# A change to a kernel

A Trainium2 kernel in Tile for eight cores. Each change is traced through the code before it is run; then its result is given, and at the end why.

## The inputs

From the reference program:

~~~python
kernel_name = 'mk_conv_seq_d1_conv_nchw256_124839'
_drawn_inputs = setup_float32
def setup_float32(seed: int = 0):
    np.random.seed(seed)
    _w = jnp.asarray
    def _rec_inputs():
        import jax
        import jax.numpy as jnp
        _gk = jax.random.key(0)
        x = 7.22e-05 + 1 * jax.random.normal(jax.random.fold_in(_gk, 1), (32, 256, 32, 32), jnp.float32)
        return x
    x = _rec_inputs()
    def _L0_conv_setup():
        import jax, jax.numpy as jnp
        import numpy as np
        EPS = 1e-05
        GROUPS = 8
        def group_norm(x, w, b):
            B, C, H, W = x.shape
            xg = x.reshape(B, GROUPS, C // GROUPS, H, W)
            mu = xg.mean(axis=(2, 3, 4), keepdims=True)
            var = xg.var(axis=(2, 3, 4), keepdims=True)
            xn = ((xg - mu) * jax.lax.rsqrt(var + EPS)).reshape(B, C, H, W)
            return xn * w[None, :, None, None] + b[None, :, None, None]
        key = jax.random.key(0)
        ks = jax.random.split(key, 6)
        B, C, H, W = (32, 256, 32, 32)
        x = jax.random.normal(ks[0], (B, C, H, W), dtype=jnp.float32)
        norm_w = jnp.ones((C,), dtype=jnp.float32)
        norm_b = jnp.zeros((C,), dtype=jnp.float32)
        qkv_w = jax.random.normal(ks[1], (3 * C, C), dtype=jnp.float32) * C ** (-0.5)
        proj_w = jax.random.normal(ks[2], (C, C), dtype=jnp.float32) * C ** (-0.5)
        proj_b = jnp.zeros((C,), dtype=jnp.float32)
        return {'x': x, 'norm_w': norm_w, 'norm_b': norm_b, 'qkv_w': qkv_w, 'proj_w': proj_w, 'proj_b': proj_b}
    _L0_conv_all = _L0_conv_setup()
    _L0_conv_in = {k: v for k, v in _L0_conv_all.items() if k in ('norm_w', 'norm_b', 'qkv_w', 'proj_w', 'proj_b', )}
    del _L0_conv_all
    return {
        "x": x,
        "L0_conv_norm_w": _L0_conv_in["norm_w"],
        "L0_conv_norm_b": _L0_conv_in["norm_b"],
        "L0_conv_qkv_w": _L0_conv_in["qkv_w"],
        "L0_conv_proj_w": _L0_conv_in["proj_w"],
        "L0_conv_proj_b": _L0_conv_in["proj_b"],
    }
def setup_float32(seed=0):
    import zlib
    import numpy as np
    out = dict(_drawn_inputs(seed))
    spreads = {'L0_conv_norm_w': (1.0, 0.2), 'L0_conv_norm_b': (0.0, 0.1), 'L0_conv_proj_b': (0.0, 0.1)}
    factors = {}
    for name, (base, spread) in spreads.items():
        noise = np.random.default_rng([zlib.crc32(name.encode()), seed]).standard_normal(out[name].shape)
        drawn = base * np.exp(spread * noise) if base else spread * noise
        out[name] = jnp.asarray(drawn.astype(out[name].dtype))
    for name, factor in factors.items():
        out[name] = (out[name] * factor).astype(out[name].dtype)
    return out
def setup_inputs():
    return {k: jnp.asarray(v).astype(jnp.bfloat16) for k, v in setup_float32(0).items()}
~~~

## The kernel

This version passes the check below.

~~~python
import concourse.bass as bass
import concourse.tile as tile
from concourse import mybir
from concourse.kernels.custom_comms.operand import get_peer_info
from concourse.kernels.custom_comms.mesh import tile_mesh_allgather_device
from concourse.libnrt import ArmIdentity
BF16 = mybir.dt.bfloat16
F32 = mybir.dt.float32
I32 = mybir.dt.int32
ALU = mybir.AluOpType
ACT = mybir.ActivationFunctionType
ENG = mybir.EngineType
AX = mybir.AxisListType
NCORES = 8
C = 256
N = 1024
NIMG = 4
NH = 2
HN = N // NH
CT = 2
MT = N // 128
NS = MT // 2
EPS = 1e-5
SPLIT = (4, 5, 6, 7, 8, 9)
Z_HI = 2.0 ** 60
Z_LO = 2.0 ** -60
def input_shard_spec():
    return {"x": (("core_a", "core_b", "hbm"), None, None, None)}
def _phys_of_logical():
    return {ArmIdentity(k, n=128).logical: ArmIdentity(k, n=128).pa for k in range(128)}
def kernel(tc, ins, outs):
    nc = tc.nc
    x, out = ins["x"], outs[0]
    xv = x.rearrange("b (t p) h w -> b p t (h w)", p=128)
    xd = x.rearrange("b (t p) h w -> b t p (h w)", p=128)
    ov = out.rearrange("b (t p) h w -> b p t (h w)", p=128)
    orv = out.rearrange("(r i) (t p) h w -> i t p r (h w)", p=128, i=NIMG)
    phys = _phys_of_logical()
    blocks = [(i, h, 0, HN) for i in range(NIMG - 1) for h in range(NH)]
    blocks += [(NIMG - 1, h, q0, HN // 2) for h in range(NH) for q0 in (0, HN // 2)]
    NB = len(blocks)
    chunks = [(b, 0, CT) for b in range(NB) if b not in SPLIT]
    chunks += [(b, c2, 1) for b in SPLIT for c2 in range(CT)]
    chunks.sort()
    chunk_of = {(b, c0 + cn - 1): k for k, (b, c0, cn) in enumerate(chunks)}
    with (
        tc.sbuf_pool(name="const", bufs=1) as const,
        tc.sbuf_pool(name="xs", bufs=NIMG) as xs,
        tc.sbuf_pool(name="work", bufs=2) as work,
        tc.sbuf_pool(name="small", bufs=2) as small,
        tc.psum_pool(name="ps_s", bufs=2) as ps_s,
        tc.psum_pool(name="ps_o", bufs=2) as ps_o,
        tc.psum_pool(name="ps_g", bufs=2) as ps_g,
    ):
        recv = const.tile([128, NCORES - 1, NIMG, NH, CT, HN], BF16, name="recv")
        every = const.tile([128, NCORES, 1], F32, name="every")
        bad = const.tile([128, 1], F32, name="bad")
        with (
            tc.collective(
                replica_groups=[list(range(NCORES))], shared_outs=[recv[:], every[:]],
                sems=len(chunks) + 2
            ) as cc,
            tc.manual_schedule(engines={ENG.PE, ENG.DVE, ENG.Activation, ENG.SP, ENG.Pool}),
        ):
            xt = [xs.tile([128, NH, CT, HN], BF16, name="xt") for _ in range(NIMG)]
            wqkv = const.tile([128, 6, C], BF16, name="wqkv")
            wqkv_v = ins["L0_conv_qkv_w"].rearrange("(t p) c -> p t c", p=128)
            wp = const.tile([128, CT, C], BF16, name="wp")
            vecs = const.tile([128, 3, CT], BF16, name="vecs")
            def load_x(eng, i, h):
                eng.dma_start(out=xt[i][:, h], in_=xv[i][:, :, h * HN:(h + 1) * HN])
            nc.scalar.preload_act_table_set("natural_log_exp_and_others")
            for h in range(NH):
                for ct in range(CT):
                    nc.sync.dma_start(out=xt[0][:, h, ct], in_=xv[0][:, ct, h * HN:(h + 1) * HN])
            nc.sync.dma_start(out=wqkv[:, 0:4, :], in_=wqkv_v[:, 0:4, :])
            for k, nm in enumerate(("L0_conv_norm_w", "L0_conv_norm_b", "L0_conv_proj_b")):
                nc.sync.dma_start(
                    out=vecs[:, k, :], in_=ins[nm].rearrange("(t p) -> p t", p=128))
            nc.sync.dma_start(
                out=wp[:], in_=ins["L0_conv_proj_w"].rearrange("(t p) c -> p t c", p=128))
            nc.sync.dma_start(out=wqkv[:, 4:6, :], in_=wqkv_v[:, 4:6, :])
            for i in range(1, NIMG):
                for h in range(NH):
                    load_x(nc.sync, i, h)
            ones = const.tile([128, 512], BF16, name="ones")
            nc.vector.memset(ones[:], 1.0)
            ident = const.tile([128, 128], BF16, name="ident")
            nc.gpsimd.memset(ident[:], 0.0)
            nc.gpsimd.affine_select(
                out=ident[:], in_=ident[:], compare_op=ALU.not_equal, fill=1.0, base=0,
                pattern=[[-1, 128]], channel_multiplier=1)
            gmat = const.tile([128, 128], F32, name="gmat")
            nc.vector.memset(gmat[:], 0.0)
            for g in range(4):
                nc.vector.memset(gmat[32 * g:32 * g + 32, 32 * g:32 * g + 32], 1.0 / 64.0)
            mhalf = const.tile([128, CT], F32, name="mhalf")
            nc.vector.memset(mhalf[:], -0.5)
            zlim = const.tile([128, 2], F32, name="zlim")
            nc.gpsimd.memset(zlim[:, 0:1], -Z_HI)
            nc.gpsimd.memset(zlim[:, 1:2], Z_LO)
            eps = const.tile([128, 1], F32, name="eps")
            nc.gpsimd.memset(eps[:], EPS)
            vecf = const.tile([128, 3, CT], F32, name="vecf")
            def warm(k):
                ps = ps_s.tile([128, 2, HN], F32, name="s")
                for _ in range(k):
                    nc.tensor.matmul(ps[:, 0, :], ones[:, :128], ones[:], start=True, stop=True)
            hs, gs, vs, norms = {}, {}, {}, {}
            def norm_stats(i, h, cts=range(CT)):
                if i not in norms:
                    norms[i] = {"st": small.tile([128, NH, CT, 6], F32, name="st"),
                                "mv": small.tile([128, NH, CT, 2], F32, name="mv")}
                for ct in cts:
                    nc.vector.bn_stats(norms[i]["st"][:, h, ct, :], xt[i][:, h, ct, :])
            def norm_stats_act(i, h, ct):
                mv = norms[i]["mv"]
                junk = small.tile([128, HN], BF16, name="junk")
                nc.scalar.activation(junk[:], xt[i][:, h, ct, :], ACT.Square, scale=HN ** -0.5,
                                     accum_out=mv[:, h, ct, 1:2])
                nc.scalar.activation(junk[:], xt[i][:, h, ct, :], ACT.Identity, scale=1.0 / HN,
                                     accum_out=mv[:, h, ct, 0:1])
            def norm_aggr(h, ct):
                nc.vector.bn_aggr(norms[0]["mv"][:, h, ct], norms[0]["st"][:, h, ct])
            def norm_second(h, ct):
                mv = norms[0]["mv"][:, h, ct]
                nc.vector.scalar_tensor_tensor(mv[:, 1:2], mv[:, 0:1], mv[:, 0:1], mv[:, 1:2],
                                               ALU.mult, ALU.add)
            def norm_pre(i, eng):
                st = norms[i]["st"][:].rearrange("p h t s -> p (h t) s")
                mv = norms[i]["mv"][:].rearrange("p h t s -> p (h t) s")
                for k in range(NH * CT):
                    nc.vector.bn_aggr(mv[:, k, :], st[:, k])
                sq = small.tile([128, NH * CT], F32, name="sq")
                eng.tensor_tensor(sq[:], mv[:, :, 0], mv[:, :, 0], ALU.mult)
                eng.tensor_tensor(mv[:, :, 1], mv[:, :, 1], sq[:], ALU.add)
                mv = norms[i]["mv"]
                eng.tensor_tensor(mv[:, 0], mv[:, 0], mv[:, 1], ALU.add)
            def norm_mm(i, halves=1):
                ps = ps_g.tile([128, CT, 2], F32, name="ps")
                for h in range(halves):
                    nc.tensor.matmul(ps[:].rearrange("p t s -> p (t s)"), gmat[:],
                                     norms[i]["mv"][:, h].rearrange("p t s -> p (t s)"),
                                     start=h == 0, stop=h == halves - 1)
                norms[i]["ps"] = ps
            def norm_post(i, eng):
                gm = small.tile([128, CT, 2], F32, name="gm")
                nc.scalar.copy(gm[:], norms[i]["ps"][:])
                var = small.tile([128, CT], F32, name="var")
                eng.tensor_tensor(var[:], gm[:, :, 0], gm[:, :, 0], ALU.mult)
                eng.tensor_tensor(var[:], gm[:, :, 1], var[:], ALU.subtract)
                eng.tensor_scalar(var[:], var[:], 0.0, EPS, ALU.max, ALU.add)
                rstd = small.tile([128, CT], F32, name="rstd")
                nc.gpsimd.tensor_tensor(rstd[:], var[:], mhalf[:], ALU.pow)
                ab = small.tile([128, 2, CT], F32, name="ab")
                eng.tensor_tensor(ab[:, 0], rstd[:], vecf[:, 0], ALU.mult)
                eng.tensor_tensor(ab[:, 1], gm[:, :, 0], ab[:, 0], ALU.mult)
                eng.tensor_tensor(ab[:, 1], vecf[:, 1], ab[:, 1], ALU.subtract)
                norms[i]["ab"] = ab
                hs[i] = work.tile([128, CT, N], BF16, name="h_sb")
            def norm_post_first():
                gp = norms[0]["ps"]
                var = small.tile([128, CT], F32, name="var")
                sq = small.tile([128, CT], F32, name="sqm")
                nc.scalar.activation(sq[:], gp[:, :, 0], ACT.Square)
                nc.vector.tensor_tensor(var[:], gp[:, :, 1], sq[:], ALU.subtract)
                nc.vector.tensor_scalar(var[:], var[:], 0.0, None, ALU.max)
                lnv = small.tile([128, CT], F32, name="lnv")
                nc.scalar.activation(lnv[:], var[:], ACT.Ln, bias=eps[:])
                rstd = small.tile([128, CT], F32, name="rstd")
                nc.scalar.activation(rstd[:], lnv[:], ACT.Exp, scale=-0.5)
                mw = small.tile([128, CT], F32, name="mw")
                nc.vector.scalar_tensor_tensor(mw[:], gp[:, :, 0], -1.0, vecf[:, 0], ALU.mult,
                                               ALU.mult)
                nc.vector.tensor_copy(msb[:].rearrange("p t c -> p (t c)"), mps[:])
                ab = small.tile([128, 2, CT], F32, name="ab")
                nc.vector.tensor_tensor(ab[:, 0], rstd[:], vecf[:, 0], ALU.mult)
                for ct in range(CT):
                    nc.vector.scalar_tensor_tensor(
                        ab[:, 1, ct:ct + 1], mw[:, ct:ct + 1], rstd[:, ct:ct + 1],
                        vecf[:, 1, ct:ct + 1], ALU.mult, ALU.add)
                norms[0]["ab"] = ab
                hs[0] = work.tile([128, CT, N], BF16, name="h_sb")
            def norm_apply(i, ct, halves, on_act=False):
                ab = norms[i]["ab"]
                h0, h1 = halves
                o = hs[i][:, ct, h0 * HN:h1 * HN].rearrange("p (h n) -> p h n", h=h1 - h0)
                if on_act:
                    nc.scalar.activation(o, xt[i][:, h0:h1, ct, :], ACT.Identity,
                                         scale=ab[:, 0, ct:ct + 1], bias=ab[:, 1, ct:ct + 1])
                else:
                    nc.vector.tensor_scalar(o, xt[i][:, h0:h1, ct, :], ab[:, 0, ct:ct + 1],
                                            ab[:, 1, ct:ct + 1], ALU.mult, ALU.add)
            def gproj(i, k, evac, spare=False):
                if k == 0:
                    gs[i] = work.tile([128, CT, N], BF16, name="g_sb")
                h, c2 = divmod(k, CT)
                ps = (ps_o.tile([128, 512], F32, name="po") if spare else
                      ps_g.tile([128, 512], F32, name="ps"))
                for ct in range(CT):
                    nc.tensor.matmul(ps[:], msb[:, ct, c2 * 128:(c2 + 1) * 128],
                                     hs[i][:, ct, h * HN:(h + 1) * HN],
                                     start=ct == 0, stop=ct == 1)
                evac(gs[i][:, c2, h * HN:(h + 1) * HN], ps[:])
            def vproj(i, k, evac):
                if k == 0:
                    vs[i] = work.tile([128, MT, C], BF16, name="v_sb")
                ps = ps_g.tile([128, 512], F32, name="ps")
                for q in range(2):
                    mt = 2 * k + q
                    for ct in range(CT):
                        nc.tensor.matmul(ps[:, q * C:(q + 1) * C],
                                         hs[i][:, ct, mt * 128:(mt + 1) * 128],
                                         wvp[:, ct, :], start=ct == 0, stop=ct == 1)
                evac(vs[i][:, 2 * k:2 * k + 2, :].rearrange("p m c -> p (m c)"), ps[:])
            pts, pss, rzs, pzs, pos = {}, {}, {}, {}, {}
            def cols(b):
                i, h, q0, w = blocks[b]
                return i, h, slice(q0, q0 + w), w, 1024 // w
            def wide(dt, k, w, size, name):
                t = work.tile([128, size], dt, name=name)
                return t[:, :k * w].rearrange("p (k w) -> p k w", w=w)
            def scores(b, j):
                i, h, qs, w, kt = cols(b)
                if j == 0:
                    pts[b] = wide(BF16, MT, w, MT * HN, "pt")
                pt = pts[b]
                ps = ps_s.tile([128, kt, w], F32, name="s")
                for k in range(kt):
                    mt = kt * j + k
                    for ct in range(CT):
                        nc.tensor.matmul(ps[:, k, :], hs[i][:, ct, mt * 128:(mt + 1) * 128],
                                         gs[i][:, ct, h * HN + qs.start:h * HN + qs.stop],
                                         start=ct == 0, stop=ct == 1)
                nc.scalar.activation(pt[:, kt * j:kt * (j + 1), :], ps[:], ACT.Exp,
                                     scale=C ** -0.5)
            def tree(b, kt, name="s1"):
                while kt > 1:
                    kt //= 2
                    w = cols(b)[3]
                    s1 = wide(BF16, kt, w, HN, name)
                    nc.vector.tensor_tensor(s1[:], pss[b][:, 0:kt], pss[b][:, kt:2 * kt], ALU.add)
                    pss[b] = s1
            def keysum(b, j):
                w, kt = cols(b)[3:]
                pt = pts[b]
                if kt == NS:
                    first = pss.get(b)
                    pss[b] = pt[:, kt * j:kt * (j + 1)]
                    tree(b, kt, "s0" if j == 0 else "s1")
                    if j == 1:
                        both = wide(BF16, 1, w, w, "s2")
                        nc.vector.tensor_tensor(both, first[:], pss[b][:], ALU.add)
                        pss[b] = both
                    return
                if j == 1:
                    pss[b] = wide(BF16, kt, w, N, "sm")
                    nc.vector.tensor_tensor(pss[b][:], pt[:, 0:kt], pt[:, kt:2 * kt], ALU.add)
                elif j > 1:
                    nc.vector.tensor_tensor(pss[b][:], pss[b][:], pt[:, kt * j:kt * (j + 1)],
                                            ALU.add)
                if kt * (j + 1) == MT:
                    tree(b, kt)
            zbad = const.tile([128, NB, 2], F32, name="zbad")
            def zcheck(b):
                pz = pzs[b]
                for k in range(2):
                    junk = small.tile([128, HN], BF16, name="zjunk")
                    nc.scalar.activation(junk[:, :pz.shape[-1]], pz[:], ACT.Relu,
                                         scale=1.0 - 2.0 * k, bias=zlim[:, k:k + 1],
                                         accum_out=zbad[:, b, k:k + 1])
            def zsum(b, more=(), check=True):
                w = cols(b)[3]
                pz = ps_g.tile([128, w], F32, name="ps")
                parts = [pss[b][:, 0], *more]
                for k, part in enumerate(parts):
                    nc.tensor.matmul(pz[:], ones[:, :128], part, start=k == 0,
                                     stop=k == len(parts) - 1)
                lz = wide(F32, 1, w, HN, "lz")[:, 0]
                nc.scalar.activation(lz, pz[:], ACT.Ln)
                rz = wide(F32, 1, w, HN, "rz")[:, 0]
                nc.scalar.activation(rz, lz, ACT.Exp, scale=-1.0)
                rzs[b] = rz
                pzs[b] = pz
                if check:
                    zcheck(b)
            def pv(b, c2, m0, m1):
                i, h, qs, w, kt = cols(b)
                if m0 == 0:
                    pos[b, c2] = ps_o.tile([128, w], F32, name="po")
                for mt in range(m0, m1):
                    nc.tensor.matmul(pos[b, c2][:], vs[i][:, mt, c2 * 128:(c2 + 1) * 128],
                                     pts[b][:, mt, :], start=mt == 0, stop=mt == MT - 1)
            def finish(b, c2, eng=nc.vector):
                i, h, qs, w, kt = cols(b)
                t = wide(F32, 1, w, HN, "t")[:, 0]
                nc.vector.tensor_tensor(t, pos[b, c2][:], rzs[b], ALU.mult)
                o = xt[i][:, h, c2, qs]
                if b < NB - 2:
                    eng.scalar_tensor_tensor(o, t, vecf[:, 2, c2:c2 + 1], o, ALU.add, ALU.add)
                else:
                    eng.tensor_tensor(o, t, xpb[:, c2, qs], ALU.add)
                if (b, c2) in chunk_of:
                    send(chunk_of[b, c2])
            def own_store(b, c2):
                i, h, qs, w, kt = cols(b)
                nc.scalar.dma_start(out=ov[i][:, c2, h * HN + qs.start:h * HN + qs.stop],
                                    in_=xt[i][:, h, c2, qs])
            sent = cc.sems[len(chunks) + 1]
            def sends_done():
                for arm in tc.SwitchCoreId([ENG.Pool], n=128):
                    rank = arm.logical % NCORES
                    if rank != 0:
                        p = get_peer_info(arm.pa, phys[arm.logical - rank])
                        cc.wait_inc(sent, len(chunks) * bin(p.peer_dma_mask).count("1"),
                                    acquire_for_writing=[t[:] for t in xt], block_collective=True)
            def send(k):
                b, c0, cn = chunks[k]
                i, h, qs, w, kt = cols(b)
                cs = slice(c0, c0 + cn)
                for arm in tc.SwitchCoreId([ENG.Pool, ENG.SP], n=128):
                    rank = arm.logical % NCORES
                    dst = phys[arm.logical - rank]
                    if rank != 0:
                        p = get_peer_info(arm.pa, dst)
                        cc.remote_dma(
                            recv[:, rank - 1, i, h, cs, qs], xt[i][:, h, cs, qs], remote_sem=cc.sems[k],
                            local_sem=sent, pid=p.peer_pid, routing_id=p.peer_routing_id,
                            dma_engine_mask=p.peer_dma_mask)
                    else:
                        inc = sum(
                            bin(get_peer_info(phys[arm.logical + r], dst).peer_dma_mask).count("1")
                            for r in range(1, NCORES))
                        if k == 0:
                            cc.wait_entry_barrier(synchronizes=[])
                        ohs = slice(h * HN + qs.start, h * HN + qs.stop)
                        if b < NB - 2:
                            nc.sync.dma_start(out=ov[i][:, cs, ohs], in_=xt[i][:, h, cs, qs])
                        cc.wait_inc(cc.sems[k], inc, acquire=[recv[:, :, i, h, cs, qs]])
                        for c2 in range(c0, c0 + cn):
                            nc.sync.dma_start(out=orv[i, c2][:, 1:, ohs],
                                              in_=recv[:, :, i, h, c2, qs])
            act_evac = nc.scalar.copy
            dve_evac = nc.vector.tensor_copy
            warm(9)
            norm_stats(0, 0, (0,))
            norm_stats_act(0, 0, 1)
            norm_aggr(0, 0)
            norm_stats(0, 1, (0,))
            norm_second(0, 0)
            norm_stats(0, 1, (1,))
            norm_aggr(1, 0)
            norm_aggr(1, 1)
            norm_second(1, 0)
            norm_second(1, 1)
            norm_mm(0, NH)
            msb = const.tile([128, CT, C], BF16, name="msb")
            mps = ps_o.tile([128, 512], F32, name="po")
            for ct in range(CT):
                for ot in range(CT):
                    nc.tensor.matmul(mps[:, ct * C:(ct + 1) * C],
                                     wqkv[:, ot, ct * 128:(ct + 1) * 128],
                                     wqkv[:, 2 + ot, :], start=ot == 0, stop=ot == 1)
            nc.vector.tensor_copy(vecf[:], vecs[:])
            norm_post_first()
            wpt = const.tile([128, CT, C], BF16, name="wpt")
            pt_ = ps_g.tile([128, 1024], BF16, name="ps")
            for ot in range(CT):
                for c2 in range(CT):
                    nc.tensor.transpose(pt_[:, (2 * ot + c2) * 128:(2 * ot + c2 + 1) * 128],
                                        wp[:, c2, ot * 128:(ot + 1) * 128], ident[:])
            nc.scalar.copy(wpt[:].rearrange("p t c -> p (t c)"), pt_[:, :512])
            warm(5)
            norm_apply(0, 0, (0, 1))
            norm_apply(0, 1, (0, 1))
            norm_apply(0, 0, (1, 2), on_act=True)
            norm_apply(0, 1, (1, 2))
            for k in range(2):
                gproj(0, k, act_evac if k % 2 else dve_evac)
            wvp = const.tile([128, CT, C], BF16, name="wvp")
            ps = ps_o.tile([128, 512], F32, name="po")
            for ct in range(CT):
                for ot in range(CT):
                    nc.tensor.matmul(ps[:, ct * C:(ct + 1) * C],
                                     wqkv[:, 4 + ot, ct * 128:(ct + 1) * 128],
                                     wpt[:, ot, :], start=ot == 0, stop=ot == 1)
            nc.scalar.copy(wvp[:].rearrange("p t c -> p (t c)"), ps[:])
            for k in range(2, 4):
                gproj(0, k, act_evac if k % 2 else dve_evac, spare=k > 2)
            xpb = const.tile([128, CT, HN], F32, name="xpb")
            for b in range(NB - 1):
                i, h, qs, w, kt = cols(b)
                ns = MT // kt
                nxt = i + 1
                first = h == 0 and qs.start == 0
                for j in range(ns):
                    scores(b, j)
                    if first and nxt < NIMG and j == (2 if b == 0 else 0):
                        norm_mm(nxt)
                        norm_post(nxt, nc.gpsimd)
                    s0, s1 = 4 * j // ns, 4 * (j + 1) // ns
                    for s in range(s0, s1):
                        if first:
                            vproj(i, s, act_evac)
                        elif nxt < NIMG:
                            for k in ((), (0,), (1,), (2, 3))[s] if b == 1 else (s,):
                                gproj(nxt, k, act_evac)
                        if b > 0:
                            c2, q = divmod(s, 2)
                            late = blocks[b - 1][3] < HN
                            if s == 1 and not late:
                                zsum(b - 1)
                            pv(b - 1, c2, q * 4, (q + 1) * 4)
                            if s == 1 and late:
                                zsum(b - 1)
                            if s == 1:
                                finish(b - 1, 0)
                    if first and nxt < NIMG:
                        if b == 0 and j < NH:
                            norm_stats(nxt, j)
                        if b == 0 and j == 1:
                            norm_pre(nxt, nc.gpsimd)
                        if j == 3 or b > 0 and j == 2:
                            for ct in range(CT) if b == 0 else (j - 2,):
                                norm_apply(nxt, ct, (0, NH))
                    elif not first and nxt + 1 < NIMG:
                        if j < NH:
                            norm_stats(nxt + 1, j)
                        elif j == NH:
                            norm_pre(nxt + 1, nc.gpsimd)
                    keysum(b, j)
                if b > 0:
                    finish(b - 1, 1)
                if b == 2:
                    for c2 in range(CT):
                        nc.gpsimd.tensor_scalar(xpb[:, c2], xt[NIMG - 1][:, NH - 1, c2],
                                                vecf[:, 2, c2:c2 + 1], None, ALU.add)
            a, b = NB - 2, NB - 1
            half = MT // 2
            scores(b, 0)
            pv(a, 0, 0, MT)
            zsum(a, check=False)
            keysum(b, 0)
            finish(a, 0)
            scores(b, 1)
            own_store(a, 0)
            zcheck(a)
            pv(a, 1, 0, MT)
            late = wide(BF16, half // 2, HN // 2, N, "sm")
            nc.vector.tensor_tensor(late, pts[b][:, half:half + half // 2],
                                    pts[b][:, half + half // 2:], ALU.add)
            finish(a, 1)
            pv(b, 0, 0, half)
            zsum(b, [late[:, m] for m in range(half // 2)], check=False)
            own_store(a, 1)
            pv(b, 0, half, MT)
            finish(b, 0)
            zcheck(b)
            own_store(b, 0)
            pv(b, 1, 0, MT)
            finish(b, 1)
            own_store(b, 1)
            nc.vector.tensor_reduce(bad[:], zbad[:], AX.XY, ALU.max)
            cc.remote_dma_broadcast_einops(
                every[:], bad[:], remote_sem=cc.sems[len(chunks)], repeat="R p f -> S p R f")
            sends_done()
            cc.wait_inc(cc.sems[len(chunks)], 16, acquire=[every[:]])
            flag = const.tile([128, 2], F32, name="flag")
            nc.vector.tensor_reduce(flag[:, 0:1], every[:], AX.XY, ALU.max)
            flagi = const.tile([128, 1], I32, name="flagi")
            nc.vector.tensor_scalar(flagi[:], flag[:, 0:1], 0.0, None, ALU.is_gt)
        redo = nc.values_load(flagi[0:1, 0:1], min_val=0, max_val=1,
                              skip_runtime_bounds_check_because="the result of a comparison")
        with tc.If(redo, preferred_fallthrough_block=False):
            flat = recv[:].rearrange("p a b c d e -> p (a b c d e)")
            n = NH * CT * HN
            with tc.For_i(0, NIMG) as img:
                i = 0
                norms.clear()
                xf = xs.tile([128, CT, N], BF16, name="xt")
                xt[i] = xf[:].rearrange("p c (h n) -> p h c n", h=NH)
                for ct in range(CT):
                    nc.gpsimd.dma_start(
                        out=xf[:, ct],
                        in_=xd[bass.ds(img, 1), ct].rearrange("b p n -> p (b n)"))
                for h in range(NH):
                    norm_stats(i, h)
                norm_pre(i, nc.vector)
                norm_mm(i)
                norm_post(i, nc.vector)
                for ct in range(CT):
                    norm_apply(i, ct, (0, NH))
                for k in range(4):
                    gproj(i, k, dve_evac)
                    vproj(i, k, act_evac)
                with tc.For_i(0, N, 128) as q0:
                    qs = bass.ds(q0, 128)
                    ps = ps_s.tile([128, 2, HN], F32, name="s")
                    for k in range(2):
                        for ct in range(CT):
                            nc.tensor.matmul(ps[:, k, :], gs[i][:, ct, qs],
                                             hs[i][:, ct, k * HN:(k + 1) * HN],
                                             start=ct == 0, stop=ct == 1)
                    mx = small.tile([128, 4], F32, name="mx")
                    nc.vector.tensor_reduce(mx[:, 0:1], ps[:], AX.XY, ALU.max)
                    nc.vector.tensor_scalar(mx[:, 1:2], mx[:, 0:1], -(C ** -0.5), None, ALU.mult)
                    p_sb = work.tile([128, N], BF16, name="sm")
                    nc.scalar.activation(p_sb[:], ps[:].rearrange("p k q -> p (k q)"), ACT.Exp,
                                         scale=C ** -0.5, bias=mx[:, 1:2], accum_out=mx[:, 2:3])
                    nc.vector.reciprocal(mx[:, 3:4], mx[:, 2:3])
                    nc.vector.tensor_scalar(p_sb[:], p_sb[:], mx[:, 3:4], None, ALU.mult)
                    pt_ = ps_g.tile([128, N], BF16, name="ps")
                    for mt in range(MT):
                        nc.tensor.transpose(pt_[:, mt * 128:(mt + 1) * 128],
                                            p_sb[:, mt * 128:(mt + 1) * 128], ident[:])
                    pt = wide(BF16, MT, 128, MT * HN, "pt")
                    nc.scalar.copy(pt.rearrange("p m q -> p (m q)"), pt_[:])
                    po = ps_o.tile([128, CT, 128], F32, name="po")
                    for c2 in range(CT):
                        for mt in range(MT):
                            nc.tensor.matmul(po[:, c2], vs[i][:, mt, c2 * 128:(c2 + 1) * 128],
                                             pt[:, mt, :], start=mt == 0, stop=mt == MT - 1)
                        nc.vector.scalar_tensor_tensor(
                            xf[:, c2, qs], po[:, c2], vecf[:, 2, c2:c2 + 1], xf[:, c2, qs],
                            ALU.add, ALU.add)
                nc.gpsimd.tensor_copy(flat[:, bass.ds(img * n, n)],
                                      xf[:].rearrange("p c n -> p (c n)"))
            for i in range(NIMG):
                a = NIMG * n + (i % 3) * NCORES * n
                got = flat[:, a:a + NCORES * n].rearrange("p (r f) -> p r f", r=NCORES)
                tile_mesh_allgather_device(
                    tc, got, flat[:, i * n:(i + 1) * n], "R p f -> S p R f",
                    replica_groups=[list(range(NCORES))])
                got = got.rearrange("p r (c n) -> p r c n", c=CT)
                for c2 in range(CT):
                    nc.gpsimd.dma_start(out=orv[i, c2], in_=got[:, :, c2])
~~~

## The check

Each version is built for the chip and then run in the instruction-level simulator with its race detector on. The run must end, and the outputs must be finite and agree with the reference within bounds. A version can fail by a data race, a semaphore race, a deadlock, NaN or inf, wrong values, a read of memory that it has not written, or a refusal by the build. The simulator fills memory that was never written with NaN and refuses most reads of bytes that still belong to an earlier tile. Tile gives a tile its slot at its first write; tiles of one tag take their slots in the order in which the code first writes them, while other ready work may be reordered; a deadlock over slots is found when the kernel is built.

## Change 1, to the kernel above

~~~diff
--- before.py
+++ after.py
@@ -1,6 +1,7 @@
 import concourse.bass as bass
 import concourse.tile as tile
 from concourse import mybir
+from concourse.bass_isa import ReduceOp
 from concourse.kernels.custom_comms.operand import get_peer_info
 from concourse.kernels.custom_comms.mesh import tile_mesh_allgather_device
 from concourse.libnrt import ArmIdentity
@@ -94,6 +95,10 @@
             nc.vector.memset(gmat[:], 0.0)
             for g in range(4):
                 nc.vector.memset(gmat[32 * g:32 * g + 32, 32 * g:32 * g + 32], 1.0 / 64.0)
+            gmask = const.tile([128, 4, 2 * CT], F32, name="gmask")
+            nc.vector.memset(gmask[:], 0.0)
+            for g in range(4):
+                nc.vector.memset(gmask[32 * g:32 * g + 32, g], 0.125)
             mhalf = const.tile([128, CT], F32, name="mhalf")
             nc.vector.memset(mhalf[:], -0.5)
             zlim = const.tile([128, 2], F32, name="zlim")
@@ -126,26 +131,37 @@
                 mv = norms[0]["mv"][:, h, ct]
                 nc.vector.scalar_tensor_tensor(mv[:, 1:2], mv[:, 0:1], mv[:, 0:1], mv[:, 1:2],
                                                ALU.mult, ALU.add)
-            def norm_pre(i, eng):
+            def norm_pre(i):
+                pool = nc.gpsimd
                 st = norms[i]["st"][:].rearrange("p h t s -> p (h t) s")
                 mv = norms[i]["mv"][:].rearrange("p h t s -> p (h t) s")
                 for k in range(NH * CT):
                     nc.vector.bn_aggr(mv[:, k, :], st[:, k])
                 sq = small.tile([128, NH * CT], F32, name="sq")
-                eng.tensor_tensor(sq[:], mv[:, :, 0], mv[:, :, 0], ALU.mult)
-                eng.tensor_tensor(mv[:, :, 1], mv[:, :, 1], sq[:], ALU.add)
+                pool.tensor_tensor(sq[:], mv[:, :, 0], mv[:, :, 0], ALU.mult)
+                pool.tensor_tensor(mv[:, :, 1], mv[:, :, 1], sq[:], ALU.add)
                 mv = norms[i]["mv"]
-                eng.tensor_tensor(mv[:, 0], mv[:, 0], mv[:, 1], ALU.add)
-            def norm_mm(i, halves=1):
+                pool.tensor_tensor(mv[:, 0], mv[:, 0], mv[:, 1], ALU.add)
+                each = mv[:, 0].rearrange("p t s -> p (t s)")
+                m4 = small.tile([128, 4, 2 * CT], F32, name="m4")
+                pool.tensor_tensor(m4[:], gmask[:],
+                                   each.unsqueeze(1).to_broadcast([128, 4, 2 * CT]), ALU.mult)
+                r4 = small.tile([128, 4, 2 * CT], F32, name="r4")
+                pool.partition_all_reduce(r4[:].rearrange("p g k -> p (g k)"),
+                                          m4[:].rearrange("p g k -> p (g k)"), 128, ReduceOp.add)
+                pool.tensor_tensor(r4[:], r4[:], gmask[:], ALU.mult)
+                pool.tensor_tensor(r4[:, 0:2], r4[:, 0:2], r4[:, 2:4], ALU.add)
+                pool.tensor_tensor(r4[:, 0], r4[:, 0], r4[:, 1], ALU.add)
+                norms[i]["gm"] = r4[:, 0].rearrange("p (t s) -> p t s", s=2)
+            def norm_mm(i):
                 ps = ps_g.tile([128, CT, 2], F32, name="ps")
-                for h in range(halves):
+                for h in range(NH):
                     nc.tensor.matmul(ps[:].rearrange("p t s -> p (t s)"), gmat[:],
                                      norms[i]["mv"][:, h].rearrange("p t s -> p (t s)"),
-                                     start=h == 0, stop=h == halves - 1)
+                                     start=h == 0, stop=h == NH - 1)
                 norms[i]["ps"] = ps
-            def norm_post(i, eng):
-                gm = small.tile([128, CT, 2], F32, name="gm")
-                nc.scalar.copy(gm[:], norms[i]["ps"][:])
+            def norm_post(i):
+                eng, gm = nc.gpsimd, norms[i]["gm"]
                 var = small.tile([128, CT], F32, name="var")
                 eng.tensor_tensor(var[:], gm[:, :, 0], gm[:, :, 0], ALU.mult)
                 eng.tensor_tensor(var[:], gm[:, :, 1], var[:], ALU.subtract)
@@ -271,19 +287,26 @@
                                          accum_out=zbad[:, b, k:k + 1])
             def zsum(b, more=(), check=True):
                 w = cols(b)[3]
+                if w == HN:
+                    pz = work.tile([128, w], F32, name="z")
+                    nc.gpsimd.partition_all_reduce(pz[:], pss[b][:, 0], 128, ReduceOp.add)
+                    pzs[b] = pz
+                    return
                 pz = ps_g.tile([128, w], F32, name="ps")
                 parts = [pss[b][:, 0], *more]
                 for k, part in enumerate(parts):
                     nc.tensor.matmul(pz[:], ones[:, :128], part, start=k == 0,
                                      stop=k == len(parts) - 1)
-                lz = wide(F32, 1, w, HN, "lz")[:, 0]
-                nc.scalar.activation(lz, pz[:], ACT.Ln)
-                rz = wide(F32, 1, w, HN, "rz")[:, 0]
-                nc.scalar.activation(rz, lz, ACT.Exp, scale=-1.0)
-                rzs[b] = rz
                 pzs[b] = pz
+                zinv(b)
                 if check:
                     zcheck(b)
+            def zinv(b):
+                w = cols(b)[3]
+                rz = wide(F32, 1, w, HN, "rz")[:, 0]
+                nc.scalar.activation(rz, pzs[b][:], ACT.Ln)
+                nc.scalar.activation(rz, rz, ACT.Exp, scale=-1.0)
+                rzs[b] = rz
             def pv(b, c2, m0, m1):
                 i, h, qs, w, kt = cols(b)
                 if m0 == 0:
@@ -353,7 +376,7 @@
             norm_aggr(1, 1)
             norm_second(1, 0)
             norm_second(1, 1)
-            norm_mm(0, NH)
+            norm_mm(0)
             msb = const.tile([128, CT, C], BF16, name="msb")
             mps = ps_o.tile([128, 512], F32, name="po")
             for ct in range(CT):
@@ -396,8 +419,7 @@
                 for j in range(ns):
                     scores(b, j)
                     if first and nxt < NIMG and j == (2 if b == 0 else 0):
-                        norm_mm(nxt)
-                        norm_post(nxt, nc.gpsimd)
+                        norm_post(nxt)
                     s0, s1 = 4 * j // ns, 4 * (j + 1) // ns
                     for s in range(s0, s1):
                         if first:
@@ -409,7 +431,8 @@
                             c2, q = divmod(s, 2)
                             late = blocks[b - 1][3] < HN
                             if s == 1 and not late:
-                                zsum(b - 1)
+                                zinv(b - 1)
+                                zcheck(b - 1)
                             pv(b - 1, c2, q * 4, (q + 1) * 4)
                             if s == 1 and late:
                                 zsum(b - 1)
@@ -419,18 +442,21 @@
                         if b == 0 and j < NH:
                             norm_stats(nxt, j)
                         if b == 0 and j == 1:
-                            norm_pre(nxt, nc.gpsimd)
-                        if j == 3 or b > 0 and j == 2:
-                            for ct in range(CT) if b == 0 else (j - 2,):
-                                norm_apply(nxt, ct, (0, NH))
+                            norm_pre(nxt)
+                        if b > 0 and j >= 2:
+                            norm_apply(nxt, j - 2, (0, NH))
                     elif not first and nxt + 1 < NIMG:
                         if j < NH:
+                            for ct in range(CT) if b == 1 and j == 0 else ():
+                                norm_apply(nxt, ct, (0, NH))
                             norm_stats(nxt + 1, j)
                         elif j == NH:
-                            norm_pre(nxt + 1, nc.gpsimd)
+                            norm_pre(nxt + 1)
                     keysum(b, j)
                 if b > 0:
                     finish(b - 1, 1)
+                if w == HN:
+                    zsum(b)
                 if b == 2:
                     for c2 in range(CT):
                         nc.gpsimd.tensor_scalar(xpb[:, c2], xt[NIMG - 1][:, NH - 1, c2],
@@ -485,9 +511,8 @@
                         in_=xd[bass.ds(img, 1), ct].rearrange("b p n -> p (b n)"))
                 for h in range(NH):
                     norm_stats(i, h)
-                norm_pre(i, nc.vector)
-                norm_mm(i)
-                norm_post(i, nc.vector)
+                norm_pre(i)
+                norm_post(i)
                 for ct in range(CT):
                     norm_apply(i, ct, (0, NH))
                 for k in range(4):
~~~

### Trace

1. Hunks in order.
- Import of `ReduceOp`.
- New const tile `gmask` [128, 4, 4] F32, with five DVE memsets.
- `norm_pre` loses its `eng` argument. On Pool it adds `m4`, `r4` and a `partition_all_reduce`, and stores `norms[i]["gm"]`.
- `norm_mm` always runs two halves. `norm_post` reads `gm` from SBUF, and the ACT copy and the small `gm` tile go.
- `zsum` gains a Pool branch for w == 512 with tag `z` in `work`. `zinv` is new, and `lz` goes.
- Call sites: `norm_mm(0)`; the main loop loses `norm_mm(nxt)`; `zinv` and `zcheck` stand where `zsum(b - 1)` stood; `norm_apply(1)` moves to b = 1; `zsum(b)` ends each wide block; the redo loop drops `norm_mm`.

2. Does the new group reduction give the same mean? `gmat` holds 1/64 over 32 partitions, and each partition's two halves are summed. The new code has `nc.vector.memset(gmask[32 * g:32 * g + 32, g], 0.125)`. Take partition 40 (g = 1): m4[40, 1, :] = 0.125·each and its slots 0, 2, 3 are 0. The reduction leaves 0.125·sum(group g) in r4[p, g] on all partitions. The second multiply by `gmask` gives 1/64·sum in the partition's own slot and zero elsewhere. Then slots 0:2 += 2:4, and slot 0 += slot 1, so slot 0 holds the own-group mean. 0.125² = 1/64, the constant of `gmat`.

3. Shapes of those operands. `each` is `mv[:, 0]` flattened to [128, 4]; `unsqueeze(1).to_broadcast([128, 4, 4])` is a zero step in a free dim, with partitions still in dim 0. `r4[:, 0].rearrange("p (t s) -> p t s", s=2)` is [128, 2, 2], and `gm[:, :, 0]` is the mean column, matching mv's order t, s. The in-place adds write exactly the elements they read as in0. Everything is SBUF, so the ban on Pool touching PSUM is met; the old `gm` copy out of PSUM is what is no longer needed.

4. Who orders `m4` before the cross-partition read? The Trainium skill's GPSIMD page warns that consecutive Pool instructions do not order the eight cores, so a read of another core's partitions needs a wait on the producer's semaphore. Both instructions access the tile `m4`, a recorded read-after-write; `tc.manual_schedule` fixes the order while dependencies are still tracked per tile. The same holds for the chain into `r4`, where later accesses stay in each core's own partitions. No access goes through an untracked address.

5. Does every `gm` exist before `norm_post`? Image 1: `norm_pre(1)` at b = 0, j = 1; `norm_post(1)` at b = 0, j = 2. Image 2: pre at b = 1, j = 2; post at b = 2, j = 0. Image 3: pre at b = 3, post at b = 4. With two `r4` slots no live one is displaced. Image 0 takes `norm_mm(0)` and `norm_post_first`, which reads `norms[0]["ps"]`, still set. In the redo, `norms.clear()` is followed by stats, pre and post for i = 0, so `gm` is set there too.

6. Is `hs[1]` written before it is read? The application at b = 0, j = 3 is gone. At b = 1, w = 512, kt = 2, ns = 4. For j = 0 the gproj list `((), (0,), (1,), (2, 3))[s]` is empty at s = 0; then both `norm_apply(1, ct, (0, NH))` run. At j = 1 `gproj(1, 0)` reads complete `hs[1]`. Blocks 2 and 4 apply ct 0 at j = 2 and ct 1 at j = 3, and gproj follows in blocks 3 and 5. `hs[2]` takes the slot of `hs[0]`, whose last reader is `scores(1, 3)`, issued earlier. xt[1] is first overwritten by `finish(2, 0)` in block 3, after that application.

7. The z path: is `pzs[b - 1]` always there? Blocks 0 to 5 are 512 wide; each ends with `if w == HN: zsum(b)`, after `keysum(b, 3)` made `pss[b]` a one-slot s1 tile. Block b + 1 runs `zinv(b)` at s == 1. First trip: zsum(0) ends b = 0, zinv(0) in b = 1. Last: zsum(5) ends b = 5; b = 6 has ns = 2, and j = 0 covers s = 0, 1, so zinv(5) runs there. Blocks 6 and up are 256 wide: `late` is true, and `zsum` takes PSUM, calls `zinv` itself, then `zcheck`. The two tail calls also have w = 256, with `check=False` and explicit zchecks. `rz` is Ln then Exp on the same ACT addresses, tracked as a dependency.

8. Can the slots or queues close a cycle? DVE order in block b has `finish(b-1, 0)` (at s == 1), keysum(b, 3), then `finish(b-1, 1)`. Pool has any send after that finish, then the reduction of block b. ACT reaches zinv(b) in block b + 1. So finish(b) needs zinv(b), which needs the reduction of b, which needs only keysum(b, 3) and earlier sends: every edge points backwards. Tag `z` has two slots, and z(b - 2) is finished with in block b - 1. For `s1`, block 6 writes it twice at j = 1; the second write needs zsum(5) done on Pool, and zsum(5) stands earlier and waits for nothing in block 6. The rank-0 waits and the send semaphores keep their counts, as chunks are untouched.

9. PSUM: `ps_g` loses users only, so no new bank sharing. ACT reads `z` in SBUF; Relu, Ln and Exp take SBUF operands. `zcheck` slices `junk` to `pz.shape[-1]` = 512.

10. Space is near the limit, so in bytes per partition, rounded to 32. Const before: recv 114688, weights, matrices and the rest 13440, total 128128. xs 16384. Work: 12288 + 8192 + sm 2048 + s0, s1 2048 + s2 512 + lz, rz, t 6144 = 31232, doubled 62464. Small: 2464, doubled 4928. Sum 211904. The change adds gmask 64, m4 128, r4 128, removes gm 64, and swaps lz for z evenly: 212160. 208 KiB is 212992, so 832 remain. The page's figure is approximate, and any scratch a Pool reduction takes is not printed.

11. Operand of the reduction: bf16 `pss[b][:, 0]` [128, 512] into F32 `z`. The sum is kept in F32, so the printed values lose nothing against the matmul with `ones`. Whether the builder accepts mixed dtypes there the Trainium skill does not say. It does name cross-partition reduction as GpSimd work.

12. Weighing: no ordering, index or value fault was found. The riskiest new access is the all-reduce reading `m4` and `pss[b]` across partitions; tile-tracked dependencies close it, with `zsum(b)` placed after `keysum(b, j)`. What is left is a build refusal over the mixed dtype or the 832 spare bytes. The forecast is that the version passes.

Verdict before the run: it passes the check (chance of passing: 79 in 100).

### Result

The version passed the check.

## Why change 1 passed

A near version read memory that it had not written, or went out of bounds:

~~~text
concourse.bass_interp.WorkerFailure: Worker process crashed during simulation: 1 (exit code 1), 2 (exit code 1), 3 (exit code 1), 4 (exit code 1), 5 (exit code 1), 6 (exit code 1), 7 (exit code 1), 8 (exit code 1)
Worker 1 raised RuntimeError: Attempt to read data for sbuf tensor h_sb_333 (id: 51) accessed memory that's uninitialized
(The other workers' errors are in this exception's `raised`, and on stderr.)
~~~

From that version to this one:

~~~diff
--- before.py
+++ after.py
@@ -448,6 +448,6 @@
                     elif not first and nxt + 1 < NIMG:
                         if j < NH:
-                            if b == 1:
-                                norm_apply(nxt, j, (0, NH))
+                            for ct in range(CT) if b == 1 and j == 0 else ():
+                                norm_apply(nxt, ct, (0, NH))
                             norm_stats(nxt + 1, j)
                         elif j == NH:
~~~

The easiest place to break was the moved normalisation of image 1. `norm_apply` no longer runs for it in block 0, so `hs[1]` must be filled in block 1 before `gproj` uses it.

In block 1, ns = 4, so trip j covers s = j. The list `((), (0,), (1,), (2, 3))[s]` starts `gproj(1, 0)` at j = 1. Its loop `for ct in range(CT)` contracts over both channel tiles of `hs[i][:, ct, h * HN:(h + 1) * HN]`. The apply stands after that s loop in the same trip.

The near version wrote `norm_apply(nxt, j, (0, NH))`: tile 0 at j = 0, and tile 1 at j = 1, after `gproj(1, 0)` had already been issued. Its message, an uninitialized read of `h_sb_333`, names a tile with the name `h_sb`. The two versions differ only in when tile 1 is applied, so the unwritten read is the ct = 1 operand of that matmul.

The passing line `for ct in range(CT) if b == 1 and j == 0 else ():` writes both tiles at j = 0, where the projection list is empty. The rule comes from the code's order together with the check's refusal of unwritten reads. Tile orders a read behind writes that stand before it, so a later write cannot serve it.

The other new chain holds too: `zsum(b)` follows `keysum(b, j)`, and `zinv(b - 1)` comes one block later.

The trace in hindsight. Step 8's "needs only keysum(b, 3) and earlier sends" is too narrow: in blocks 0 to 4 `norm_pre` or `norm_post` work also stands on Pool before `zsum(b)`; it too is issued earlier, so no cycle follows. Step 6 decided it: it ran block 1 by hand, found the projection list empty at s = 0 and both applies at j = 0, so `gproj(1, 0)` at j = 1 reads a complete `hs[1]`. That is exactly where the near version failed. Step 12 ranked the Pool all-reduce as riskier. The step 10 total recounts to 212160 bytes, with 832 below 212992. The pass settles the two open doubts of steps 10 to 12 for build and simulator: the bf16-to-F32 reduction was accepted and the space sufficed. Step 4's per-tile tracking under `tc.manual_schedule` rested on builder behaviour not printed in the kernel; core overlap on a chip was not run.

To carry over. When a producer that fills a tile piece by piece is moved later in a software-pipelined loop, list the trip and in-trip position of each piece against the first consumer, which may contract over all pieces at once.
